# A change to a kernel

A Trainium2 kernel in raw Bass. Each change is traced through the code before it is run; then its result is given, and at the end why.

## The inputs

From the reference program:

~~~python
kernel_name = 'mk_gnn_resnorm_d1_gnn_r8_42d599'
_drawn_inputs = setup_inputs
def setup_inputs(seed: int=0):
    np.random.seed(seed)
    _w = jnp.asarray
    def _rec_inputs():
        import jax
        import jax.numpy as jnp
        _gk = jax.random.key(seed)
        x = -0.000202 + 1 * jax.random.normal(jax.random.fold_in(_gk, 1), (6250, 128), jnp.float32)
        src = jax.random.randint(jax.random.fold_in(_gk, 2), (100000,), 0, 6250, jnp.int32)
        dst = jnp.minimum((6250 * jax.random.uniform(jax.random.fold_in(_gk, 3), (100000,)) ** 2.0).astype(jnp.int32), 49999)
        _o = jnp.argsort(dst, stable=True)
        src = src[_o]
        dst = dst[_o]
        return (x, src, dst)
    x, src, dst = _rec_inputs()
    def _L0_gnn_setup():
        import jax, jax.numpy as jnp
        import numpy as np
        N_NODES = 6250
        N_EDGES = 100000
        NODE_DIM = 128
        HIDDEN = 256
        def _glorot(key, shape):
            fan_in, fan_out = (shape[0], shape[1])
            lim = np.sqrt(6.0 / (fan_in + fan_out)).astype(np.float32)
            return jax.random.uniform(key, shape, jnp.float32, -lim, lim)
        key = jax.random.key(seed)
        ks = jax.random.split(key, 12)
        node_features = jax.random.normal(ks[0], (N_NODES, NODE_DIM), jnp.float32)
        edge_index = jax.random.randint(ks[1], (2, N_EDGES), 0, N_NODES, jnp.int64)
        return {'node_features': node_features, 'edge_index': edge_index, 'Wm1': _glorot(ks[2], (2 * NODE_DIM, HIDDEN)), 'bm1': jnp.zeros((HIDDEN,), jnp.float32), 'Wm2': _glorot(ks[3], (HIDDEN, HIDDEN)), 'bm2': jnp.zeros((HIDDEN,), jnp.float32), 'Wm3': _glorot(ks[4], (HIDDEN, NODE_DIM)), 'bm3': jnp.zeros((NODE_DIM,), jnp.float32), 'Wn1': _glorot(ks[5], (2 * NODE_DIM, HIDDEN)), 'bn1': jnp.zeros((HIDDEN,), jnp.float32), 'Wn2': _glorot(ks[6], (HIDDEN, NODE_DIM)), 'bn2': jnp.zeros((NODE_DIM,), jnp.float32)}
    _L0_gnn_all = _L0_gnn_setup()
    _L0_gnn_in = {k: v for k, v in _L0_gnn_all.items() if k in ('Wm1', 'bm1', 'Wm2', 'bm2', 'Wm3', 'bm3', 'Wn1', 'bn1', 'Wn2', 'bn2')}
    del _L0_gnn_all
    return {'x': x, 'src': src, 'dst': dst, 'L0_gnn_Wm1': _L0_gnn_in['Wm1'], 'L0_gnn_bm1': _L0_gnn_in['bm1'], 'L0_gnn_Wm2': _L0_gnn_in['Wm2'], 'L0_gnn_bm2': _L0_gnn_in['bm2'], 'L0_gnn_Wm3': _L0_gnn_in['Wm3'], 'L0_gnn_bm3': _L0_gnn_in['bm3'], 'L0_gnn_Wn1': _L0_gnn_in['Wn1'], 'L0_gnn_bn1': _L0_gnn_in['bn1'], 'L0_gnn_Wn2': _L0_gnn_in['Wn2'], 'L0_gnn_bn2': _L0_gnn_in['bn2']}
def setup_inputs(seed=0):
    import zlib
    import numpy as np
    out = dict(_drawn_inputs(seed))
    spreads = {'L0_gnn_bm1': (0.0, 0.79),
     'L0_gnn_bm2': (0.0, 0.382),
     'L0_gnn_bm3': (0.0, 0.382),
     'L0_gnn_bn1': (0.0, 0.1),
     'L0_gnn_bn2': (0.0, 0.1)}
    factors = {}
    for name, (base, spread) in spreads.items():
        noise = np.random.default_rng([zlib.crc32(name.encode()), seed]).standard_normal(out[name].shape)
        drawn = base * np.exp(spread * noise) if base else spread * noise
        out[name] = jnp.asarray(drawn.astype(out[name].dtype))
    for name, factor in factors.items():
        out[name] = (out[name] * factor).astype(out[name].dtype)
    return out
~~~

## The kernel

This version passes the check below. Parts that the changes do not touch are left out, as marked.

~~~python
from contextlib import ExitStack
import numpy as np
import concourse.bass as bass
from concourse import mybir
F32 = mybir.dt.float32
F32R = mybir.dt.float32r
I32 = mybir.dt.int32
I16 = mybir.dt.int16
ALU = mybir.AluOpType
ACT = mybir.ActivationFunctionType
AX = mybir.AxisListType
P = 128
TB = 2
EB = TB * P
U = 4
R = 4
RB = 4
RC = 2
SPAN = 64
EPS = 1e-5
WHY = "worked out from nodes' numbers"
def gnn_layer(nc, x, src, dst, Wm1, bm1, Wm2, bm2, Wm3, bm3, Wn1, bn1, Wn2, bn2, out):
    N, D = x.shape
    (E,) = src.shape
    H = Wm1.shape[1]
    KH = H // P
    NW = -(-N // P)
    NLAST = N - (NW - 1) * P
    NB = -(-E // EB)
    NB = -(-NB // U) * U
    GR = 4
    BG = NB // GR
    NI = NB // U
    PAD_DST = NW * P - 1
    GW = 4
    NG = -(-NW // GW)
    HC = H + 2
    NFE = (NW * P - 1) // SPAN
    assert D == P and H == 2 * P and BG <= P and NI >= 3 and NW >= 4 and NW * P > N
    assert NW <= 64 and NFE < 128 and U == R and U % RB == 0 and U == 2 * RC
    a_table = nc.dram_tensor("a_table", [NW * P, H], F32, kind="Internal").ap()
    b_table = nc.dram_tensor("b_table", [(NW * P + SPAN) * 2, H], F32, kind="Internal").ap()
    rel_dram = nc.dram_tensor("rel_dram", [NB, EB], I16, kind="Internal").ap()
    mm_dram = nc.dram_tensor("mm_dram", [NB, 2], I32, kind="Internal").ap()
    with ExitStack() as ctx:
        def sb(name, shape, dt):
            return ctx.enter_context(nc.sbuf_tensor(name, shape, dt))
        def sem(name):
            return ctx.enter_context(nc.semaphore(name))
        f_x = sb("f_x", [P, NW, D], F32)
        agg = sb("agg", [P, NW * HC], F32)
        iota16 = sb("iota16", [P, TB, P], I16)
        node_half_i = sb("node_half_i", [P, NFE + 1], I32)
        node_half = sb("node_half", [P, NFE + 1], F32)
        first_node = sb("first_node", [P, NW], F32)
        src_idx = sb("src_idx", [P, NB * TB], I32)
        dst_col = sb("dst_col", [P, NB * TB], F32)
        words_sp = sb("words_sp", [1, NB], I32)
        words_act = sb("words_act", [1, NB + 8], I32)
        words_pe = sb("words_pe", [1, NB + 8], I32)
        words_dve = sb("words_dve", [1, NB + 8], I32)
        w2 = sb("w2", [P, 2, KH, H], F32R)
        b2_bc = sb("b2_bc", [P, TB, H], F32)
        b1_rows = sb("b1_rows", [2, 2 * H], F32R)
        b3_rows = sb("b3_rows", [2, D], F32R)
        bn2_rows = sb("bn2_rows", [2, D], F32R)
        w3 = sb("w3", [P, KH, D], F32)
        wn1 = sb("wn1", [P, 2, H], F32)
        wn2 = sb("wn2", [P, KH, D], F32)
        bn1_col = sb("bn1_col", [P, KH], F32)
        ones2 = sb("ones2", [2, P], F32R)
# ... lines 72 to 81 left out
        FAR = 2
        WORK = 16800
        work = sb("work", [P, WORK], F32)
        bank = [ctx.enter_context(nc.psum_tensor(f"bank{i}", [P, 512], F32)) for i in range(8)]
        SUM, SUM_MORE = 4, 5
# ... lines 87 to 89 left out
        class Carve:
            def __init__(self, region, limit):
                self.region, self.at, self.limit = region, 0, limit
            def __call__(self, *shape):
                cols = int(np.prod(shape))
                v = self.region[:, self.at:self.at + cols]
                self.at += cols
                assert self.at <= self.limit, self.at
                if len(shape) == 2:
                    return v.rearrange("p (a b) -> p a b", a=shape[0])
                if len(shape) == 3:
                    return v.rearrange("p (a b c) -> p a b c", a=shape[0], b=shape[1])
                if len(shape) == 4:
                    return v.rearrange("p (a b c d) -> p a b c d", a=shape[0], b=shape[1], c=shape[2])
                return v
        carve = Carve(a_edge[:, :, :].rearrange("p a h -> p (a h)"), R * TB * H)
        edges_in = carve(2 * GR * EB).bitcast(I32)
        carve = Carve(work, WORK)
        row_win = carve(2 * NB).bitcast(I32)
        row_in = carve(2 * NB).bitcast(I32)
        row_far = carve(NB + 2).bitcast(I32)
        row_more = carve(NB).bitcast(I32)
        row_flush = carve(NB).bitcast(I32)
        row_cross = carve(NB).bitcast(I32)
        edges_f = carve(2 * GR, EB)
        rel_win = carve(GR, EB)
        rel16 = carve(GR * EB // 2).bitcast(I16)
        rows_in = carve(H + 2 * D)
        rows_hi = carve(H + 2 * D)
        rows_lo = carve(H + 2 * D)
        minmax = carve(2 * GR)
        minmax_i = carve(2 * GR).bitcast(I32)
        first_win = carve(GR).bitcast(I32)
        first_of_win = carve(GR)
        w_stage = carve(4 * H)
# ... lines 125 to 127 left out
        carve = Carve(work, WORK)
# ... lines 129 to 148 left out
        s_lo = sem("s_bias_parts")
        s_split = sem("s_weights_split")
        s_ef = sem("s_edges_as_float")
        s_mm = sem("s_min_max")
        s_wi = sem("s_min_max_int")
        s_rel = sem("s_edges_relative")
        s_scr = sem("s_scratch_stored")
        s_row = sem("s_rows_loaded")
        s_rw = sem("s_words_made")
        s_et = sem("s_edges_transposed")
        s_ec = sem("s_edge_columns")
        s_x = [sem(f"s_x_loaded{g}") for g in range(NG)]
        s_xz = sem("s_last_x_zeroed")
        s_xt = sem("s_x_transposed")
        s_xh = sem("s_x_hi")
        s_xl = sem("s_x_lo")
        s_ab = sem("s_ab_product")
        s_ac = sem("s_a_copied")
        s_as = [sem(f"s_a_stored{k}") for k in range(2)]
# ... lines 168 to 186 left out
        s_seed = sem("s_b2_in_bank")
        s_h2h = sem("s_h2_hi")
        s_h2l = sem("s_h2_lo")
        s_oh = sem("s_onehot_made")
        s_ohm = sem("s_further_onehot_made")
        s_sg = sem("s_segments_summed")
        s_sgm = sem("s_further_segments_summed")
        s_add = sem("s_sums_added")
        s_fin = sem("s_sums_finished")
        s_fw = sem("s_final_weights_loaded")
        s_f1 = sem("s_count_clamped")
        s_f2 = sem("s_count_inverted")
        s_fm = sem("s_mean")
        s_fmt = sem("s_mean_transposed")
        s_fc = sem("s_features_copied")
        s_fcx = sem("s_final_x_copied")
        s_fr = sem("s_mask_row")
        s_fg = sem("s_message_product")
        s_fa = sem("s_message_copied")
# ... lines 206 to 216 left out
        def size(g):
            return min(GW, NW - g * GW) if 0 <= g < NG else 0
        def x_parts(g):
            return 1 if g < NG - 1 else 1 + (size(g) > 1)
        def pair(g, q):
            return 2 * g + q + 1
        def bodies(e, body):
            body(0)
            with nc.Fori(1, NI - 1, engines=bass.OrderedEngineSet([e.engine]), head_slot={e.engine: 0}) as i:
                body(i)
            body(NI - 1)
        def there(i, k):
            return not isinstance(i, int) or 0 <= U * i + k < NB
        def steps(i):
            return range(U + 3) if isinstance(i, int) and i == NI - 1 else range(U)
        def load_words(e, words, first, n, top):
            return nc.values_load_multi_w_load_instructions(
                words[0:1, bass.ds(first, n)], engines=[e.engine], min_val=0, max_val=top,
                skip_runtime_bounds_check_because=WHY)[1]
        def within(v, low, top):
            return nc.s_assert_within(v, low, top, skip_runtime_bounds_check_because=WHY)
        ACT_TOP = PAD_DST + 2**13 * NFE
        PE_TOP = NFE + 128 * (NW - 1)
        DVE_TOP = (NW - 1) + 64 + 128 * NFE + 2**14 * (NW - 1) + 2**20
        full = E // EB
        assert (GR - 1) * BG <= full
        loads = []
        for n in range(2):
            for g in range(GR):
                rows = min(full - g * BG, BG)
                if rows:
                    loads.append((n, g, 0, rows, EB))
            if E % EB:
                loads.append((n, GR - 1, rows, 1, E % EB))
        NPAIR = pair(NG - 1, (size(NG - 1) + 1) // 2 - 1)
        block = ctx.enter_context(nc.Block())
        @block.sync
        def _(sp):
            def load_x(g):
                n = size(g)
                whole = n if g < NG - 1 else n - 1
                if whole:
                    sp.dma_start(f_x[:, g * GW:g * GW + whole, :],
                                 x[g * GW * P:(g * GW + whole) * P, :].rearrange("(w p) d -> p w d", p=P)
                                 ).then_inc(s_x[g], 16)
                if whole < n:
                    sp.wait_ge(s_xz, 1)
                    sp.dma_start(f_x[0:NLAST, NW - 1, :], x[N - NLAST:N, :]).then_inc(s_x[g], 16)
            for g in range(2):
                load_x(g)
# ... lines 267 to 304 left out
            for k in range(2):
                sp.wait_ge(s_bs[k], 16 * ((NG + 1 - k) // 2))
            sp.wait_ge(s_rw, 10)
            def body(i):
                first = load_words(sp, words_sp, i * U, U, PAD_DST)
                for k in range(U):
                    if there(i, k - RB):
                        sp.wait_ge(s_ex, i * U + (k - RB + (2 if k % 2 == 0 else 1)))
                    if k % 2 == 0:
                        sp.dma_start(rel[:, k // 2, :].rearrange("p (b e) -> p b e", b=2),
                                     rel_dram[bass.ds(i * U + k, 2), :].partition_broadcast(P)
                                     ).then_inc(s_rc[k // 2], 16)
                    sp.dma_start(b_win[:, k % RB, :].bitcast(F32),
                                 b_table[bass.ds(first[k] * 2, P), :]).then_inc(s_bw[k % RB], 16)
# ... lines 319 to 329 left out
            for k in range(2):
                sp.wait_ge(s_fst[k], 16 * ((NG + 1 - k) // 2 + (k == last and size(NG - 1) > 1)))
        @block.gpsimd
        def _(pool):
            pool.memset(edges_in[:, (GR - 1) * EB:GR * EB], PAD_DST).then_inc(s_pad, 1)
            pool.memset(edges_in[:, (2 * GR - 1) * EB:2 * GR * EB], 0).then_inc(s_pad, 1)
            pool.memset(f_x[:, NW - 1, :], 0.0).then_inc(s_xz, 1)
            pool.memset(ident[:, :], 0.0).then_inc(s_zeros, 1)
            pool.wait_ge(s_zeros, 1)
# ... lines 339 to 348 left out
            pool.memset(zeros[:, :], 0.0).then_inc(s_const, 1)
            pool.memset(words_act[0:1, :], 0).then_inc(s_wz, 1)
            pool.memset(words_pe[0:1, :], 0).then_inc(s_wz, 1)
            pool.memset(words_dve[0:1, :], 0).then_inc(s_wz, 1)
            pool.memset(row_flush[0:1, :], 1).then_inc(s_wz, 1)
            pool.memset(row_far[0:1, :], 0).then_inc(s_const, 1)
            pool.wait_ge(s_edges, 16 * len(loads))
            pool.tensor_copy(edges_f[0:BG, :, :], edges_in[0:BG, :].rearrange("p (g e) -> p g e", g=2 * GR)
                             ).then_inc(s_ef, 1)
# ... lines 358 to 360 left out
            pool.wait_ge(s_ec, GR)
            pool.wait_ge(s_rw, 10)
            for b in range(NB):
                if b >= R:
# ... lines 365 to 371 left out
        def _(act):
# ... lines 373 to 384 left out
            for g in range(NG + 1):
# ... lines 386 to 396 left out
                for q in range((n + 1) // 2):
                    m = min(n - 2 * q, 2)
                    k = (g - 1) % 2
                    act.wait_ge(s_ab, pair(g - 1, q))
                    if g >= 3 and q == 0:
                        act.wait_ge(s_as[k], (g - 1) // 2 * 16)
                        act.wait_ge(s_bs[k], (g - 1) // 2 * 16)
                    act.copy(a_out[:, k, 2 * q:2 * q + m, :],
                             bank[2 + q][:, 0:m * H].rearrange("p (w h) -> p w h", h=H)).then_inc(s_ac, 1)
                    act.copy(b_out[:, k, 2 * q:2 * q + m, 0, :].bitcast(F32R),
                             bank[4 + q][:, 0:m * H].rearrange("p (w h) -> p w h", h=H)).then_inc(s_bh, 1)
            act.wait_ge(s_b2, 32)
            act.wait_ge(s_bits, 3)
            act.wait_ge(s_rw, 10)
            more = act.alloc_register("far_rows_act")
            act.reg_mov(more, 1)
            def load_far(word):
                with act.If(word > 2**13 - 1):
                    with act.Fori(1, within(word >> 13, 1, NFE) + 1) as j:
                        act.wait_ge(s_exf, more)
                        act.reg_add(more, more, 1)
                        node = within((word & (2**13 - 1)) + j * SPAN, 0, NW * P)
                        act.dma_start(b_far[:, :].bitcast(F32), b_table[bass.ds(node * 2, P), :]
                                      ).then_inc(s_bf, 16)
            def body(i):
                if isinstance(i, int) and i == 0:
                    load_far(load_words(act, words_act, 0, 1, ACT_TOP)[0])
                word = load_words(act, words_act, i * U + 1, U, ACT_TOP)
                for k in steps(i):
                    if there(i, k):
                        act.wait_ge(s_ex, i * U + (k + 1))
                        act.activation(h1[:, k % 2, 0, :], bank[k % 2][:, :], ACT.Relu).then_inc(s_h1h, 1)
                        if there(i, k - 2):
                            act.wait_ge(s_h2l, i * U + (k - 1))
                        act.copy(bank[2 + k % 2][:, :], b2_bc[:, :, :].rearrange("p t h -> p (t h)")
                                 ).then_inc(s_seed, 1)
                    if there(i, k - 1):
                        act.wait_ge(s_w2, i * U + k)
                        act.activation(h2_hi[:, (k - 1) % 2, :, 0:H],
                                       bank[2 + (k - 1) % 2][:, :].rearrange("p (t h) -> p t h", t=TB),
                                       ACT.Relu).then_inc(s_h2h, 1)
                    if there(i, k) and there(i, k + 1):
                        load_far(word[k])
            bodies(act, body)
            for g in range(NG + 4):
                n = size(g - 1)
                if n:
                    act.wait_ge(s_fg, g)
                    if g >= 3:
                        act.wait_ge(s_fh, g - 2)
                    act.copy(f_msg[:, (g - 1) % 2, 0:n * P], bank[4][:, 0:n * P]).then_inc(s_fa, 1)
                n = size(g)
# ... lines 449 to 469 left out
        def _(dve):
# ... lines 471 to 481 left out
            for to, a in ([(b1_rows[:, j * H:(j + 1) * H], slice(0, H)) for j in range(2)]
                          + [(b3_rows[:, :], slice(H, H + D))]
                          + [(bn2_rows[:, :], slice(H + D, H + 2 * D))]):
                dve.scalar_tensor_tensor(to, rows_lo[0:2, a], ident[0:2, 1:2], rows_hi[0:2, a],
                                         ALU.mult, ALU.add).then_inc(s_split, 1)
            dve.tensor_single_scalar(node_half_i[:, :], node_half_i[:, :], 1, ALU.arith_shift_right
                                     ).then_inc(s_half, 1)
            dve.wait_ge(s_half, 1)
            dve.tensor_copy(node_half[:, :], node_half_i[:, :]).then_inc(s_half, 1)
            def split_w2():
                dve.wait_ge(s_hi, 3)
                dve.tensor_tensor(w2[:, 1, :, :].rearrange("p k h -> p (k h)"), w_stage[:, 2 * H:4 * H],
                                  w2[:, 0, :, :].rearrange("p k h -> p (k h)").bitcast(F32), ALU.subtract
                                  ).then_inc(s_w2s, 1)
            def find_windows():
                dve.wait_ge(s_ef, 1)
                dst_f = edges_f[0:BG, 0:GR, :]
                for n, op in enumerate((ALU.min, ALU.max)):
                    dve.tensor_reduce(minmax[0:BG, n:2 * GR:2], dst_f, AX.X, op).then_inc(s_mm, 1)
                dve.wait_ge(s_mm, 2)
                dve.tensor_copy(minmax_i[0:BG, :], minmax[0:BG, :]).then_inc(s_wi, 1)
# ... lines 503 to 515 left out
            def make_words():
# ... lines 517 to 520 left out
                dve.tensor_single_scalar(row_win[0:1, :], row_in[0:1, :], 7, ALU.arith_shift_right
                                         ).then_inc(s_rw, 1)
                dve.tensor_copy(words_sp[0:1, :], lowest).then_inc(s_rw, 1)
                dve.tensor_tensor(far, highest, lowest, ALU.subtract).then_inc(s_rw, 1)
                dve.wait_ge(s_rw, 3)
                dve.tensor_single_scalar(far, far, 6, ALU.arith_shift_right).then_inc(s_rw, 1)
                dve.tensor_tensor(row_more[0:1, :], high_win, low_win, ALU.subtract).then_inc(s_rw, 1)
                dve.tensor_tensor(row_flush[0:1, 0:NB - 1], row_win[0:1, 2:2 * NB:2], row_win[0:1, 0:2 * NB - 2:2],
                                  ALU.not_equal).then_inc(s_rw, 1)
                dve.wait_ge(s_rw, 6)
                dve.scalar_tensor_tensor(words_act[0:1, 0:NB], far, float(2**13), lowest, ALU.mult, ALU.add
                                         ).then_inc(s_rw, 1)
                dve.scalar_tensor_tensor(words_pe[0:1, 3:3 + NB], row_more[0:1, :], 128.0, words_pe[0:1, 3:3 + NB],
                                         ALU.mult, ALU.add).then_inc(s_rw, 1)
                dve.scalar_tensor_tensor(words_dve[0:1, 3:3 + NB], row_more[0:1, :], float(2**14), low_win,
                                         ALU.mult, ALU.add).then_inc(s_rw, 1)
                dve.tensor_scalar(row_cross[0:1, :], row_more[0:1, :], 1.0, None, ALU.min).then_inc(s_wz, 1)
                dve.wait_ge(s_rw, 9)
                dve.wait_ge(s_wz, 5)
                dve.tensor_tensor(words_pe[0:1, 0:NB], words_pe[0:1, 0:NB], far, ALU.add).then_inc(s_wz, 1)
                dve.tensor_tensor(row_flush[0:1, :], row_flush[0:1, :], row_cross[0:1, :], ALU.max).then_inc(s_wz, 1)
                dve.scalar_tensor_tensor(words_dve[0:1, 2:2 + NB], row_cross[0:1, :], float(2**20),
                                         words_dve[0:1, 2:2 + NB], ALU.mult, ALU.add).then_inc(s_wz, 1)
                dve.wait_ge(s_wz, 8)
                dve.scalar_tensor_tensor(words_dve[0:1, 3:3 + NB], row_flush[0:1, :], 64.0,
                                         words_dve[0:1, 3:3 + NB], ALU.mult, ALU.add).then_inc(s_wz, 1)
                dve.wait_ge(s_wz, 9)
                dve.scalar_tensor_tensor(words_dve[0:1, 0:NB], row_far[0:1, 1:1 + NB], 128.0,
                                         words_dve[0:1, 0:NB], ALU.mult, ALU.add).then_inc(s_rw, 1)
            for g in range(NG + 1):
                if g == 1:
                    split_w2()
                if g == 2:
                    find_windows()
                if g == 8:
                    make_words()
                n = size(g)
                if n:
                    dve.wait_ge(s_xh, g + 1)
# ... lines 560 to 562 left out
                for q in range((n + 1) // 2):
                    m = min(n - 2 * q, 2)
                    dve.wait_ge(s_bh, pair(g - 1, q))
                    both = b_out[:, (g - 1) % 2, 2 * q:2 * q + m, :, :]
# ... lines 567 to 577 left out
            dve.wait_ge(s_zero, 1)
            dve.wait_ge(s_rw, 10)
            dve.wait_ge(s_bits, 3)
            dve.memset(bank[SUM][:, :], 0.0).then_inc(s_sz, 1)
# ... lines 582 to 589 left out
            def make_onehot_t(k):
                at = k % 2 * EB
                dve.tensor_scalar(onehot_t[:, k % 2, :], rel[:, k // 2 % RC, at:at + EB],
                                  node_half[:, 0:1], None, ALU.is_equal).then_inc(s_ot, 1)
            def make_far_onehot_t(k, j):
                dve.wait_ge(s_exf, far_t)
                dve.reg_add(far_t, far_t, 1)
                at = k % 2 * EB
                dve.tensor_scalar(onehot_t[:, FAR, :], rel[:, k // 2 % RC, at:at + EB],
                                  node_half[:, bass.ds(j, 1)], None, ALU.is_equal).then_inc(s_otf, 1)
            def far_onehots_t(k, word):
                with dve.Fori(1, within((word >> 7) & 127, 1, NFE) + 1) as j:
                    make_far_onehot_t(k, j)
            def make_onehot(slot, i, k, w, done):
                dve.scalar_tensor_tensor(
                    onehot[:, slot, :, :], iota16[:, :, :], first_node[:, bass.ds(w, 1)],
                    dst_col[:, bass.ds(i * (U * TB) + k * TB, TB)].unsqueeze(2).to_broadcast([P, TB, P]),
                    ALU.add, ALU.is_equal).then_inc(done, 1)
            def make_further_onehot(i, k, j):
                dve.reg_add(more, more, 1)
                make_onehot(FAR, i, k, j, s_ohm)
            def add_sums(b, w):
                dve.reg_add(added, added, 1)
                sums = agg[:, bass.ds(w * HC, HC)]
                return dve.tensor_tensor(sums, bank[b][:, 0:HC], sums, ALU.add).then_inc(s_add, 1)
            def finish_sums(i, k, word):
                w = word & 63
                further = (word >> 14) & 63
                dve.wait_ge(s_sg, i * U + (k + 1))
                add_sums(SUM, within(w, 0, NW - 1))
                dve.reg_mov(summed, added)
                with dve.If(further > 0):
                    dve.wait_ge(s_sgm, more)
                    add_sums(SUM_MORE, within(w + 1, 1, NW - 1))
                    with dve.If(further > 1):
                        with dve.Fori(2, within(further, 2, NW - 1) + 1) as j:
                            dve.wait_ge(s_add, added)
                            make_further_onehot(i, k, j)
                            dve.wait_ge(s_sgm, more)
                            add_sums(SUM_MORE, within(w + j, 1, NW - 1))
                dve.wait_ge(s_add, summed)
                dve.memset(bank[SUM][:, 0:HC], 0.0).then_inc(s_add, 1)
                dve.reg_add(added, added, 1)
                dve.wait_ge(s_add, added)
                dve.nop().then_inc(s_fin, 1)
            dve.reg_mov(added, 1)
            dve.nop().then_inc(s_add, 1)
            def body(i):
                words = load_words(dve, words_dve, i * U, len(steps(i)), DVE_TOP)
                if isinstance(i, int) and i == 0:
                    dve.wait_ge(s_rc[0], 16)
                    make_onehot_t(0)
                    word = load_words(dve, words_act, 0, 1, ACT_TOP)[0]
                    with dve.If(word > 2**13 - 1):
                        with dve.Fori(1, within(word >> 13, 1, NFE) + 1) as j:
                            make_far_onehot_t(0, j)
                for k in steps(i):
                    word = words[k]
                    if there(i, k) and there(i, k + 1):
                        if (k + 1) % 2 == 0:
                            dve.wait_ge(s_rc[(k + 1) // 2 % RC], (i + (k + 1) // U) * 16 + 16)
                        make_onehot_t(k + 1)
                    if there(i, k - 2):
                        dve.wait_ge(s_h2h, i * U + (k - 1))
                        dve.scalar_tensor_tensor(h2_lo[:, k % 2, :, :],
                                                 bank[2 + k % 2][:, :].rearrange("p (t h) -> p t h", t=TB),
                                                 0.0, h2_hi[:, k % 2, :, 0:H].bitcast(F32),
                                                 ALU.max, ALU.subtract).then_inc(s_h2l, 1)
                    if there(i, k):
                        dve.wait_ge(s_h1h, i * U + (k + 1))
                        dve.scalar_tensor_tensor(h1[:, k % 2, 1, :], bank[k % 2][:, :], 0.0,
                                                 h1[:, k % 2, 0, :].bitcast(F32), ALU.max, ALU.subtract
                                                 ).then_inc(s_h1l, 1)
                    if there(i, k - 3):
                        with dve.If((word & 64) > 0):
                            finish_sums(i, k - 3, word)
                    if there(i, k - 2):
                        make_onehot(k % 2, i, k - 2, 0, s_oh)
                        with dve.If(word > 2**20 - 1):
                            make_further_onehot(i, k - 2, 1)
                    if there(i, k) and there(i, k + 1):
                        with dve.If((word & (127 * 2**7)) > 0):
                            far_onehots_t(k + 1, word)
            bodies(dve, body)
            agg3 = agg[:, :].rearrange("p (w c) -> p w c", c=HC)
            def reciprocal_counts(g):
                n, k = size(g), g % 2
                dve.tensor_scalar(f_cnt[:, k, 0:n], agg3[:, g * GW:g * GW + n, H:H + 1]
                                  .rearrange("p w o -> p (w o)"), 1.0, None, ALU.max).then_inc(s_f1, 1)
                dve.wait_ge(s_f1, g + 1)
                dve.reciprocal(f_rec[:, k, 0:n], f_cnt[:, k, 0:n]).then_inc(s_f2, 1)
            def means(g):
                n, k = size(g), g % 2
                for j in range(n):
                    ins = dve.tensor_scalar(f_mean[:, k, j, :], agg[:, (g * GW + j) * HC:(g * GW + j + 1) * HC],
                                            f_rec[:, k, j:j + 1], None, ALU.mult)
                ins.then_inc(s_fm, 1)
            reciprocal_counts(0)
            dve.wait_ge(s_f2, 1)
            means(0)
            for g in range(NG + 5):
# ... lines 691 to 694 left out
                if n:
# ... lines 696 to 699 left out
                    dve.scalar_tensor_tensor(y.rearrange("p (w d) -> p w d", d=D),
                                             f_x[:, (g - 4) * GW:(g - 4) * GW + n, :], 2.0,
                                             bank[7][:, 0:n * D].rearrange("p (w d) -> p w d", d=D),
                                             ALU.mult, ALU.add).then_inc(s_fy, 1)
                    dve.wait_ge(s_fy, g - 3)
                    for j in range(n):
# ... lines 706 to 712 left out
                if n:
# ... lines 714 to 716 left out
                    dve.tensor_scalar(f_ve[:, k, 0:n], f_mv[:, k, 0:n, 1:2].rearrange("p w o -> p (w o)"),
                                      EPS, None, ALU.add).then_inc(s_fe, 1)
                n = size(g)
                if n:
# ... lines 721 to 738 left out
        def _(pe):
            pe.wait_ge(s_const, 8)
            for g in range(NG + 1):
# ... lines 742 to 754 left out
                for q in range((n + 1) // 2):
# ... lines 756 to 761 left out
                    for w in range(m):
                        v = slice((2 * q + w) * P, (2 * q + w + 1) * P)
                        for c in range(2):
                            for n_, (xp, a) in enumerate(((xh, 0), (xh, 1), (xl, 0))):
                                ins = pe.matmul(bank[2 + 2 * c + q][:, w * H:(w + 1) * H], xp[:, 1 - k, v],
                                                wab[:, a, c * H:(c + 1) * H],
                                                start=(c == 0 and w == 0 and n_ == 0), stop=(n_ == 2),
                                                skip_group_check=True)
                    ins.then_inc(s_ab, 1)
# ... lines 771 to 774 left out
            for n in range(2):
                for g in range(GR):
                    for t in range(TB):
                        rows = edges_f[0:BG, GR + g, :] if n == 0 else rel_win[0:BG, g, :]
                        ins = pe.transpose(bank[n * GR + g][:, t * BG:(t + 1) * BG], rows[:, t * P:(t + 1) * P],
                                           ident[0:BG, 0:BG])
                    ins.then_inc(s_et, 1)
            pe.wait_ge(s_ec, 2 * GR)
            pe.wait_ge(s_w2s, 1)
            for b in (2, 3, SUM):
                pe.matmul(bank[b][:, :], ones2[:, :], w2[0:2, 0, :, :].rearrange("p k h -> p (k h)"),
                          start=True, stop=True).then_inc(s_bits, 1)
            pe.wait_ge(s_rw, 10)
            far_e = pe.alloc_register("far_spans_pe")
            more = pe.alloc_register("further_windows_pe")
            far_b = pe.alloc_register("far_rows_pe")
            pe.reg_mov(far_e, 0)
            pe.reg_mov(far_b, 0)
            pe.reg_mov(more, 0)
            pe.nop().then_inc(s_exf, 1)
            def expand(rows, hot, k):
                for h in range(KH):
                    ins = pe.matmul(bank[k % 2][:, h * EB:(h + 1) * EB], rows[:, h * P:(h + 1) * P], hot,
                                    start=False, stop=True, skip_group_check=True)
                return ins
            def expand_far(k):
                pe.reg_add(far_e, far_e, 1)
                pe.wait_ge(s_otf, far_e)
                pe.reg_add(far_b, far_b, 16)
                pe.wait_ge(s_bf, far_b)
                expand(b_far[:, :], onehot_t[:, FAR, :], k).then_inc(s_exf, 1)
            def sum_segments(to, slot, k, start):
                for t in range(TB):
                    pe.matmul(to[:, 0:HC], onehot[:, slot, t, :], h2_hi[:, k % 2, t, :], start=(start and t == 0),
                              stop=False, skip_group_check=True)
                    ins = pe.matmul(to[:, 0:H], onehot[:, slot, t, :], h2_lo[:, k % 2, t, :], start=False,
                                    stop=(t == TB - 1), skip_group_check=True)
                return ins
            def sum_further(k):
                pe.reg_add(more, more, 1)
                pe.wait_ge(s_ohm, more)
                sum_segments(bank[SUM_MORE], FAR, k, True).then_inc(s_sgm, 1)
            def body(i):
                words = load_words(pe, words_pe, i * U, len(steps(i)), PE_TOP)
                for k in steps(i):
                    word = words[k]
                    if there(i, k):
                        for t in range(TB):
                            pe.wait_ge(s_g[k % R * TB + t], i * 16 + 16)
                            for h in range(KH):
                                ins = pe.matmul(bank[k % 2][:, h * EB + t * P:h * EB + (t + 1) * P],
                                                a_edge[:, k % R * TB + t, h * P:(h + 1) * P], ident[:, :],
                                                start=(t == 0 and h == 0), stop=False, is_transpose=True,
                                                skip_group_check=True)
                        ins.then_inc(s_ta, 1)
                        with pe.If(word > 0):
                            spans = word & 127
                            with pe.If(spans > 0):
                                with pe.Fori(1, within(spans, 1, NFE) + 1):
                                    expand_far(k)
                        pe.wait_ge(s_ot, i * U + (k + 1))
                        pe.wait_ge(s_bw[k % RB], i * (U // RB * 16) + (k // RB * 16 + 16))
                        expand(b_win[:, k % RB, :], onehot_t[:, k % 2, :], k).then_inc(s_ex, 1)
                    if there(i, k - 3):
                        pe.wait_ge(s_h2l, i * U + (k - 2))
                        pe.wait_ge(s_oh, i * U + (k - 2))
                        sum_segments(bank[SUM], (k - 3) % 2, k - 3, False).then_inc(s_sg, 1)
                        with pe.If(word > 127):
                            with pe.Fori(1, within(word >> 7, 1, NW - 1) + 1):
                                sum_further(k - 3)
                    if there(i, k - 1):
                        j = (k - 1) % 2
                        pe.wait_ge(s_seed, i * U + k)
                        pe.wait_ge(s_h1l, i * U + k)
                        for t in range(TB):
                            to = bank[2 + j][:, t * H:(t + 1) * H]
                            for a, b in ((0, 0), (0, 1), (1, 0)):
                                for h in range(KH):
                                    ins = pe.matmul(to, h1[:, j, a, h * EB + t * P:h * EB + (t + 1) * P],
                                                    w2[:, b, h, :], start=False, stop=(a == 1 and h == KH - 1),
                                                    skip_group_check=True)
                        ins.then_inc(s_w2, 1)
# ... lines 857 to 908 left out
_INS = ["x", "src", "dst"] + ["L0_gnn_" + n for n in
                              ("Wm1", "bm1", "Wm2", "bm2", "Wm3", "bm3", "Wn1", "bn1", "Wn2", "bn2")]
def kernel(**inputs):
# ... lines 912 to 916 left out
    for name in _INS:
        a = np.ascontiguousarray(inputs[name])
        arrays[f"in_{name}"] = a
        args.append(nc.dram_tensor(f"in_{name}", a.shape, mybir.dt.from_np(a.dtype), kind="ExternalInput").ap())
    shape = inputs["x"].shape
    args.append(nc.dram_tensor("out_0", shape, F32, kind="ExternalOutput").ap())
# ... lines 923 to 926 left out
~~~

## The check

Each version is built for the chip and then run in the instruction-level simulator with its race detector on. The run must end, and the outputs must be finite and agree with the reference within bounds. A version can fail by a data race, a semaphore race, a deadlock, NaN or inf, wrong values, a read of memory that it has not written, or a refusal by the build. The simulator fills memory that was never written with NaN and refuses most reads of bytes that still belong to an earlier tile.

## Change 1, to the kernel above

~~~diff
--- before.py
+++ after.py
@@ -59,6 +59,9 @@
         words_act = sb("words_act", [1, NB + 8], I32)
         words_pe = sb("words_pe", [1, NB + 8], I32)
         words_dve = sb("words_dve", [1, NB + 8], I32)
+        flags_act = sb("flags_act", [1, NI], I32)
+        flags_pe = sb("flags_pe", [1, NI + 1], I32)
+        flags_dve = sb("flags_dve", [1, NI + 1], I32)
         w2 = sb("w2", [P, 2, KH, H], F32R)
         b2_bc = sb("b2_bc", [P, TB, H], F32)
         b1_rows = sb("b1_rows", [2, 2 * H], F32R)
@@ -111,6 +114,8 @@
         row_more = carve(NB).bitcast(I32)
         row_flush = carve(NB).bitcast(I32)
         row_cross = carve(NB).bitcast(I32)
+        flag_pe = carve(NB + U).bitcast(I32)
+        flag_dve = carve(NB + U).bitcast(I32)
         edges_f = carve(2 * GR, EB)
         rel_win = carve(GR, EB)
         rel16 = carve(GR * EB // 2).bitcast(I16)
@@ -155,6 +160,7 @@
         s_scr = sem("s_scratch_stored")
         s_row = sem("s_rows_loaded")
         s_rw = sem("s_words_made")
+        s_fl = sem("s_flags_made")
         s_et = sem("s_edges_transposed")
         s_ec = sem("s_edge_columns")
         s_x = [sem(f"s_x_loaded{g}") for g in range(NG)]
@@ -235,6 +241,7 @@
                 skip_runtime_bounds_check_because=WHY)[1]
         def within(v, low, top):
             return nc.s_assert_within(v, low, top, skip_runtime_bounds_check_because=WHY)
+        FLAG_TOP = 2**U - 1
         ACT_TOP = PAD_DST + 2**13 * NFE
         PE_TOP = NFE + 128 * (NW - 1)
         DVE_TOP = (NW - 1) + 64 + 128 * NFE + 2**14 * (NW - 1) + 2**20
@@ -407,7 +414,7 @@
                              bank[4 + q][:, 0:m * H].rearrange("p (w h) -> p w h", h=H)).then_inc(s_bh, 1)
             act.wait_ge(s_b2, 32)
             act.wait_ge(s_bits, 3)
-            act.wait_ge(s_rw, 10)
+            act.wait_ge(s_fl, 4 + 2 * (U - 1))
             more = act.alloc_register("far_rows_act")
             act.reg_mov(more, 1)
             def load_far(word):
@@ -421,7 +428,7 @@
             def body(i):
                 if isinstance(i, int) and i == 0:
                     load_far(load_words(act, words_act, 0, 1, ACT_TOP)[0])
-                word = load_words(act, words_act, i * U + 1, U, ACT_TOP)
+                far = load_words(act, flags_act, i, 1, NFE)[0]
                 for k in steps(i):
                     if there(i, k):
                         act.wait_ge(s_ex, i * U + (k + 1))
@@ -436,7 +443,8 @@
                                        bank[2 + (k - 1) % 2][:, :].rearrange("p (t h) -> p t h", t=TB),
                                        ACT.Relu).then_inc(s_h2h, 1)
                     if there(i, k) and there(i, k + 1):
-                        load_far(word[k])
+                        with act.If(far > 0):
+                            load_far(load_words(act, words_act, i * U + (k + 1), 1, ACT_TOP)[0])
             bodies(act, body)
             for g in range(NG + 4):
                 n = size(g - 1)
@@ -547,6 +555,21 @@
                 dve.wait_ge(s_wz, 9)
                 dve.scalar_tensor_tensor(words_dve[0:1, 0:NB], row_far[0:1, 1:1 + NB], 128.0,
                                          words_dve[0:1, 0:NB], ALU.mult, ALU.add).then_inc(s_rw, 1)
+                dve.tensor_reduce(flags_act[0:1, :], row_far[0:1, 1:1 + NB].rearrange("p (b u) -> p b u", u=U), AX.X,
+                                  ALU.max).then_inc(s_fl, 1)
+                dve.tensor_scalar(flag_pe[0:1, :], words_pe[0:1, 0:NB + U], 1.0, None, ALU.min).then_inc(s_fl, 1)
+                dve.wait_ge(s_rw, 10)
+                dve.tensor_single_scalar(flag_dve[0:1, :], words_dve[0:1, 0:NB + U], 6, ALU.arith_shift_right
+                                         ).then_inc(s_fl, 1)
+                dve.wait_ge(s_fl, 3)
+                dve.tensor_scalar(flag_dve[0:1, :], flag_dve[0:1, :], 1.0, None, ALU.min).then_inc(s_fl, 1)
+                dve.wait_ge(s_fl, 4)
+                for k in range(U - 1, 0, -1):
+                    for flag, flags in ((flag_pe, flags_pe), (flag_dve, flags_dve)):
+                        higher = flag[0:1, k:NB + U:U] if k == U - 1 else flags[0:1, :]
+                        dve.scalar_tensor_tensor(flags[0:1, :], higher, 2.0, flag[0:1, k - 1:NB + U:U],
+                                                 ALU.mult, ALU.add).then_inc(s_fl, 1)
+                    dve.wait_ge(s_fl, 4 + 2 * (U - k))
             for g in range(NG + 1):
                 if g == 1:
                     split_w2()
@@ -635,7 +658,7 @@
             dve.reg_mov(added, 1)
             dve.nop().then_inc(s_add, 1)
             def body(i):
-                words = load_words(dve, words_dve, i * U, len(steps(i)), DVE_TOP)
+                flags = load_words(dve, flags_dve, i, -(-len(steps(i)) // U), FLAG_TOP)
                 if isinstance(i, int) and i == 0:
                     dve.wait_ge(s_rc[0], 16)
                     make_onehot_t(0)
@@ -644,12 +667,15 @@
                         with dve.Fori(1, within(word >> 13, 1, NFE) + 1) as j:
                             make_far_onehot_t(0, j)
                 for k in steps(i):
-                    word = words[k]
+                    flag = flags[k // U] & 2**(k % U)
                     if there(i, k) and there(i, k + 1):
                         if (k + 1) % 2 == 0:
                             dve.wait_ge(s_rc[(k + 1) // 2 % RC], (i + (k + 1) // U) * 16 + 16)
                         make_onehot_t(k + 1)
                     if there(i, k - 2):
+                        if there(i, k - 4):
+                            dve.wait_ge(s_sg, i * U + (k - 3))
+                        make_onehot(k % 2, i, k - 2, 0, s_oh)
                         dve.wait_ge(s_h2h, i * U + (k - 1))
                         dve.scalar_tensor_tensor(h2_lo[:, k % 2, :, :],
                                                  bank[2 + k % 2][:, :].rearrange("p (t h) -> p t h", t=TB),
@@ -660,16 +686,17 @@
                         dve.scalar_tensor_tensor(h1[:, k % 2, 1, :], bank[k % 2][:, :], 0.0,
                                                  h1[:, k % 2, 0, :].bitcast(F32), ALU.max, ALU.subtract
                                                  ).then_inc(s_h1l, 1)
-                    if there(i, k - 3):
-                        with dve.If((word & 64) > 0):
-                            finish_sums(i, k - 3, word)
-                    if there(i, k - 2):
-                        make_onehot(k % 2, i, k - 2, 0, s_oh)
-                        with dve.If(word > 2**20 - 1):
-                            make_further_onehot(i, k - 2, 1)
-                    if there(i, k) and there(i, k + 1):
-                        with dve.If((word & (127 * 2**7)) > 0):
-                            far_onehots_t(k + 1, word)
+                    with dve.If(flag > 0):
+                        word = load_words(dve, words_dve, i * U + k, 1, DVE_TOP)[0]
+                        if there(i, k - 3):
+                            with dve.If((word & 64) > 0):
+                                finish_sums(i, k - 3, word)
+                        if there(i, k - 2):
+                            with dve.If(word > 2**20 - 1):
+                                make_further_onehot(i, k - 2, 1)
+                        if there(i, k) and there(i, k + 1):
+                            with dve.If((word & (127 * 2**7)) > 0):
+                                far_onehots_t(k + 1, word)
             bodies(dve, body)
             agg3 = agg[:, :].rearrange("p (w c) -> p w c", c=HC)
             def reciprocal_counts(g):
@@ -784,7 +811,7 @@
             for b in (2, 3, SUM):
                 pe.matmul(bank[b][:, :], ones2[:, :], w2[0:2, 0, :, :].rearrange("p k h -> p (k h)"),
                           start=True, stop=True).then_inc(s_bits, 1)
-            pe.wait_ge(s_rw, 10)
+            pe.wait_ge(s_fl, 4 + 2 * (U - 1))
             far_e = pe.alloc_register("far_spans_pe")
             more = pe.alloc_register("further_windows_pe")
             far_b = pe.alloc_register("far_rows_pe")
@@ -815,9 +842,9 @@
                 pe.wait_ge(s_ohm, more)
                 sum_segments(bank[SUM_MORE], FAR, k, True).then_inc(s_sgm, 1)
             def body(i):
-                words = load_words(pe, words_pe, i * U, len(steps(i)), PE_TOP)
+                flags = load_words(pe, flags_pe, i, -(-len(steps(i)) // U), FLAG_TOP)
                 for k in steps(i):
-                    word = words[k]
+                    flag = flags[k // U] & 2**(k % U)
                     if there(i, k):
                         for t in range(TB):
                             pe.wait_ge(s_g[k % R * TB + t], i * 16 + 16)
@@ -827,8 +854,8 @@
                                                 start=(t == 0 and h == 0), stop=False, is_transpose=True,
                                                 skip_group_check=True)
                         ins.then_inc(s_ta, 1)
-                        with pe.If(word > 0):
-                            spans = word & 127
+                        with pe.If(flag > 0):
+                            spans = load_words(pe, words_pe, i * U + k, 1, PE_TOP)[0] & 127
                             with pe.If(spans > 0):
                                 with pe.Fori(1, within(spans, 1, NFE) + 1):
                                     expand_far(k)
@@ -839,9 +866,11 @@
                         pe.wait_ge(s_h2l, i * U + (k - 2))
                         pe.wait_ge(s_oh, i * U + (k - 2))
                         sum_segments(bank[SUM], (k - 3) % 2, k - 3, False).then_inc(s_sg, 1)
-                        with pe.If(word > 127):
-                            with pe.Fori(1, within(word >> 7, 1, NW - 1) + 1):
-                                sum_further(k - 3)
+                        with pe.If(flag > 0):
+                            word = load_words(pe, words_pe, i * U + k, 1, PE_TOP)[0]
+                            with pe.If(word > 127):
+                                with pe.Fori(1, within(word >> 7, 1, NW - 1) + 1):
+                                    sum_further(k - 3)
                     if there(i, k - 1):
                         j = (k - 1) % 2
                         pe.wait_ge(s_seed, i * U + k)
~~~

### Trace

1. The diff, hunk by hunk.
   - SBUF gains `flags_act` [1,98], `flags_pe` and `flags_dve` [1,99].
   - `work` gains `flag_pe` and `flag_dve`, 396 columns each.
   - Semaphore `s_fl` and constant `FLAG_TOP` are new.
   - ACT waits on `s_fl` instead of `s_rw`, loads one flag per body, and loads words inside an If.
   - `make_words` builds the flags.
   - The DVE body loads flags. `make_onehot` moves ahead of `h2_lo`, behind a new `s_sg` wait, and so ahead of `finish_sums`. Rare work goes under `flag > 0`.
   - PE waits on `s_fl`, and its word loads go under flags.

2. Sizes: NW=49, NB=392, NI=98, NFE=97. The new SBUF tensors need about 1.2 KB per partition. The printed `work` carves grow by 792 columns to about 10,100 of 16,800, but lines 125-127 and 129-148 are left out, so the exact total cannot be formed. The printed lines show no overflow.

3. ACT flags. `row_far[0:1, 1:1+NB]` in groups of 4 gives group i the batches 4i+1 to 4i+4. The body loads `words_act` at `i*U + (k+1)` for k=0..3, the same four. The first body covers 1..4, body 50 covers 201..204, and body 97 covers 389..392. Element 392 of `row_far` is covered by pool's memset. The upper bound `NFE` suits an unshifted span count. This matches.

4. PE and DVE flags. For k=3, `flag[0:1, 3:396:4]` has 99 elements (3..395) and `flag[0:1, 2:396:4]` has 99 (2..394), matching a width of 99. After k=3,2,1 bit k holds flag k. The last body reads flags 97 and 98, covering words 388 to 394. `words_pe` and `words_dve` are zeroed over 400 entries, so 392..395 are defined. Shifting `words_dve` by 6 drops only the window number, and bit 64 survives as bit 0. Could a needed action be masked? Flush, far, further and cross all lie at bit 6 or above, so none is.

5. Counts on `s_fl`: reduce 1, `flag_pe` 2, shift 3, wait 3, min 4, wait 4, then 6, 8 and 10. The waiters need 4+2*3=10. The `words_pe` add is `s_wz` increment 6 and wait 8 precedes its new reader. The `words_dve` final write is `s_rw` 10, which is awaited before the shift. Same-engine reads after writes have semaphores, as the Trainium skill's VectorE page requires. The integers stay below 2^24, so fp32 arithmetic is exact.

6. `s_rw` reaches 10 before the flags finish. Could SP load over `flag_pe` in reused `work`? SP first waits for every b store, `16 * ((NG + 1 - k) // 2)`. The last groups need DVE work traced after `make_words`, which ends on `s_fl` 10. SP is therefore held. Pool's gathers go to `a_edge`, and its loop is partly left out; no overlap with the flag rows is shown.

7. The moved `make_onehot`, write after read. At step k it fills slot k%2 for batch k-2; that slot was last read for batch k-4. `dve.wait_ge(s_sg, i*U + (k-3))` is exactly the completion of batch k-4. At i=0, k=4 does not occur in the body; at i=1, k=0 the value is 1, batch 0. In the last body k=6 waits for 391, batch 390. The slot is safe.

8. Can that new wait lock up? PE reaches the sum of batch k-4 in its step k-1. It needs `s_ot` k, made at DVE step k-2, and `s_h2l` and `s_oh` k-3, also from DVE step k-2. Far spans for batch k-1 come at the end of DVE step k-2. All lie behind DVE's position, so there is no cycle.

9. What did the old position of `make_onehot` also protect? Before the change, DVE step k ran `finish_sums(i, k - 3, word)` and then `make_onehot(..., k - 2, ...)` with `s_oh`. `finish_sums` reads `bank[SUM]` in `add_sums`, clears it with `dve.memset(bank[SUM][:, 0:HC], 0.0)`, and waits for that clear. PE step k+1 sums batch k-2 into the same bank only after `s_oh` >= k-1. Thus `s_oh` carried the finished clear to PE.

10. Now with numbers: i=1, k=1, batch 2 ending a window. DVE step 5 signals `s_oh` = 4 (batch 3), then `s_h2l` = 4, then `s_h1l` = 6, and only then enters `finish_sums` for batch 2, waiting `s_sg` 3. PE gives `s_sg` 3 in its step 5. PE step 6 then does batch 3:
   - transposes, gated by `s_g`;
   - the `s_ot` wait of 7, raised at the start of DVE step 5;
   - the `s_bw` wait, from a load which depends on earlier `s_ex`;
   - `s_h2l` >= 4 and `s_oh` >= 4, both already raised before `finish_sums`;
   - `sum_segments(bank[SUM], ...)`, with columns 0:258 written.
   
   None of these follows the read or memset of `bank[SUM]`.

11. Could another path order them? PE's step-5 W2 work needs `s_h1l` 5 and `s_seed` 5, both earlier. `s_h1l` 6 is waited only after the batch 3 sum, and is raised before `finish_sums` anyway. `s_fin` is raised after the clear, but no printed PE body line waits on it. Far or further waits (`s_otf`, `s_ohm`) exist only for rare batches. An ordinary flush with `further` = 0 and no far span has none. Pool's waits at lines 365-371 are left out; the printed lines show no `s_fin` wait for it.

12. Consequence: DVE's read of bank 5-independent `bank[SUM]` (bank 4) and its memset are unordered against PE writes in the same bank and all four quadrants. The Trainium skill's PSUM page makes this a collision. In values, batch 3 sums could be added to the old window or wiped. Up to 48 window changes occur, so the situation arises repeatedly whatever the draw.

13. Remaining PE and ACT changes: words are reloaded at `i*U + k` on PE and at `i*U + (k + 1)` on ACT, the same indices as before, within the same bounds. `SUM_MORE` stays guarded by `s_ohm`, since `make_further_onehot` still follows `finish_sums`. These close.

14. Weighing: packing, counts and reuse hold. The lost order between the clear of `bank[SUM]` and the next `sum_segments` is met at the first window flush, on any schedule, because no wait relates them. Wrong sums would be only a timing-dependent consequence. The forecast is a data race on the SUM bank.

Verdict before the run: it fails with a data race (chance of passing: 5 in 100).

### Result

The version failed with a data race.

~~~text
PsumBankConflict: PSUM bank conflict (core 0): PE WRITE(bank4) and the earlier DVE READ(bank4) both use PSUM bank 4, partitions 0-31, and nothing orders them: the earlier instruction is DVE instruction #328 and engine PE is only synchronized with DVE instructions through #326.
Prior Instruction I-4890 : DVE TensorTensor out=[dt.float32@agg_set:R[DVE_tmp_4897][[12642, 128], [1, 258]]] in=[dt.float32@bank4_set:[[512, 128], [1, 258]], dt.float32@agg_set:R[DVE_tmp_4897][[12642, 128], [1, 258]]] op=AluOpType.add  update:S[s_sums_added]++1
Current Instruction I-6962 :  PE Matmult wait:S[s_onehot_made]>=R[PE_tmp_6958] out=[dt.float32@bank4_set:[[512, 128], [1, 258]]] in=[dt.float32r@h2_hi_set+516:[[1032, 128], [1, 258]], dt.float32r@onehot_set+256:[[768, 128], [1, 128]]] start_tensor_calc=False stop_tensor_calc=False tile_size=(128, 128) tile_position=(0, 0) 
~~~

## Trying a fix

Steps 9 to 12 found this: DVE #328 is `add_sums` reading bank 4, and PE is synchronized only through #326 because early `s_onehot_made` no longer follows `finish_sums`. A repair needs a per-batch count raised after the clear; this keeps the early one-hot.

~~~diff
--- before.py
+++ after.py
@@ -200,4 +200,5 @@
         s_add = sem("s_sums_added")
         s_fin = sem("s_sums_finished")
+        s_free = sem("s_sum_bank_free")
         s_fw = sem("s_final_weights_loaded")
         s_f1 = sem("s_count_clamped")
@@ -698,4 +699,6 @@
                             with dve.If((word & (127 * 2**7)) > 0):
                                 far_onehots_t(k + 1, word)
+                    if there(i, k - 3):
+                        dve.nop().then_inc(s_free, 1)
             bodies(dve, body)
             agg3 = agg[:, :].rearrange("p (w c) -> p w c", c=HC)
@@ -865,4 +868,6 @@
                     if there(i, k - 3):
                         pe.wait_ge(s_h2l, i * U + (k - 2))
+                        if there(i, k - 4):
+                            pe.wait_ge(s_free, i * U + (k - 3))
                         pe.wait_ge(s_oh, i * U + (k - 2))
                         sum_segments(bank[SUM], (k - 3) % 2, k - 3, False).then_inc(s_sg, 1)
~~~

`finish_sums` waits for its last `s_add` before the `nop`, so `s_free` carries both the read and the clear. PE's wait for batch k-4 equals k-3 batches counted from DVE step k-1. That step needs only earlier PE work, or far expansions which precede the sum, so no cycle appears. The risks are the detector's treatment of the `nop` increment and a fault in later batches which the first one hid. Chance of passing: 85 in 100.

The patched version passed the check.

The pass confirms that the added order is enough, and that the early one-hot and the flag packing hold beside it; the patched version was not run on a chip. It cures the fault. The order is wider than the fault needs: PE's sum now waits until DVE has passed the whole preceding step in its program order, further and far one-hots included, even without a flush. Raising `s_free` before the further and far one-hots, or moving `make_onehot` back behind `finish_sums`, are other places to mend; neither was run.

## Why change 1 failed

The rule, from the message and the Trainium skill's PSUM page, is that two engines may not use one bank and quadrant unordered. Before the change, `s_oh` was raised behind the last wait of `finish_sums`, `dve.wait_ge(s_add, added)`, so it also told PE that the clear had finished. A chip risks `PSUM_COLLISION`, and sums lost or put in the wrong window (not run).

The trace in hindsight. The forecast was right, for the real cause. Step 9 decided it, by asking what the old place of `make_onehot` had protected, and steps 10 and 11 followed the counts to the unordered matmul. Recounted, one detail of step 7 is false: the last body's k=6 does not reach the new wait, because `there(i, k - 2)` is false there (388 + 4 = 392 is not below NB). The last such wait is at k=5, for 390, batch 389, and the slot is still safe. Step 3 slips at the same edge: at k=3 of the last body `there(i, k + 1)` is false, so that body loads at most words 389 to 391; its flag still covers them. The result settles the doubt in step 11 about Pool's left-out lines: they supply no ordering for this pair. Step 2 could not form the `work` total, and step 6 rested partly on left-out Pool lines. The patched version keeps the flag packing, so those parts hold under the check.

To carry over. When a signalling instruction is moved ahead of other work on its engine, list everything that its semaphore used to prove finished, such as a PSUM read and clear. Each item on which a waiting engine relies needs another order, unless one is already there.
